# A change to a kernel

A Trainium2 kernel in Tile. Each change is traced through the code before it is run; then its result is given, and at the end why.

## The inputs

From the reference program:

~~~python
kernel_name = 'mk_conv_attn_hybrid_d2_conv_nchw256_1e4387'
~~~

The reference program's inputs, by name, type and shape:

~~~text
x: float32 [4, 256, 64, 64]
L0_conv_w_off: float32 [27, 256, 3, 3]
L0_conv_b_off: float32 [27]
L0_conv_w_conv: float32 [256, 256, 3, 3]
L1_attn_gamma: float32 [256]
L1_attn_beta: float32 [256]
L1_attn_Wq: float32 [256, 256]
L1_attn_Wk: float32 [256, 256]
L1_attn_Wv: float32 [256, 256]
L1_attn_Wg: float32 [256, 256]
L1_attn_bg: float32 [256]
L1_attn_Wo: float32 [256, 256]
L1_attn_bo: float32 [256]
L1_ffn_router_w: float32 [8, 256]
L1_ffn_w1: float32 [8, 256, 256]
L1_ffn_b1: float32 [8, 256]
L1_ffn_w2: float32 [8, 256, 256]
L1_ffn_b2: float32 [8, 256]
~~~

## The kernel

This version passes the check below.

~~~python
import math
from contextlib import ExitStack
import concourse.bass as bass
import concourse.tile as tile
from concourse import mybir
from concourse.masks import make_identity
from concourse._compat import with_exitstack
F32 = mybir.dt.float32
I32 = mybir.dt.int32
AF = mybir.ActivationFunctionType
ALU = mybir.AluOpType
AX = mybir.AxisListType
PSUM = bass.MemoryType.PSUM
DRAM = bass.MemoryType.DRAM
P = 128
B, C, H, W = 4, 256, 64, 64
HW = H * W
NCH = C // P
K2 = 9
NR = HW // P
NOFF = 3 * K2
QUAD = 32
TH, TW = H + 2, W + 3
HEADS, DHEAD = 8, 32
NE = 8
BLK = 512
NT = BLK // P
RB = BLK // W
STEPS = NR * K2
NGB = 8
AHEAD = NGB + 1
LOAD_AHEAD = 6
FIRST = 32
PERIOD = 22
NBLK = HW // BLK
GROUP = 8
EPS = 1e-5
TOK = B * HW
CAP = TOK + BLK
NTILE = (2 * TOK + NE * (BLK - 1)) // BLK
NG = B * NT
ROW = C + 8
ATT_SCALE = 1.0 / math.sqrt(DHEAD) / math.sqrt(HW)
@with_exitstack
def conv_attn_moe_kernel(
    ctx: ExitStack,
    tc: tile.TileContext,
    x: bass.AP,
    w_off: bass.AP,
    b_off: bass.AP,
    w_conv: bass.AP,
    gamma: bass.AP,
    beta: bass.AP,
    wq: bass.AP,
    wk: bass.AP,
    wv: bass.AP,
    wg: bass.AP,
    bg: bass.AP,
    wo: bass.AP,
    bo: bass.AP,
    router_w: bass.AP,
    w1: bass.AP,
    b1: bass.AP,
    w2: bass.AP,
    b2: bass.AP,
    out: bass.AP,
):
    nc = tc.nc
    V, S, T, G = nc.vector, nc.scalar, nc.tensor, nc.gpsimd
    const = ctx.enter_context(tc.tile_pool(name="const", bufs=1))
    dram = ctx.enter_context(tc.tile_pool(name="dram", bufs=1, space=DRAM))
    ident = const.tile([P, P], F32, name="ident")
    make_identity(nc, ident)
    nhalf = const.tile([P, 4], F32, name="nhalf")
    G.memset(nhalf, -0.5)
    def block_diagonal(pool, name, size, value):
        m = pool.tile([P, P], F32, name=name)
        mv = m.rearrange("p (g s) -> p g s", s=size)
        G.memset(m, value)
        G.affine_select(
            out=mv, in_=mv, compare_op=ALU.is_ge, fill=0.0, base=0,
            pattern=[[-size, P // size], [0, size]], channel_multiplier=1,
        )
        G.affine_select(
            out=mv, in_=mv, compare_op=ALU.is_ge, fill=0.0, base=size - 1,
            pattern=[[size, P // size], [0, size]], channel_multiplier=-1,
        )
        return m
    def per_channel(ap, name):
        t = const.tile([P, NCH], F32, name=name)
        with nc.allow_non_contiguous_dma(reason="a small vector, one element per partition"):
            nc.sync.dma_start(t, ap.rearrange("(ch p) -> p ch", p=P))
        return t
    gamma_c = per_channel(gamma, "gamma_c")
    beta_c = per_channel(beta, "beta_c")
    bg_c = per_channel(bg, "bg_c")
    def load_weight(pool, ap, name):
        t = pool.tile([P, NCH, ap.shape[1]], F32, name=name)
        nc.sync.dma_start(t, ap.rearrange("(ch p) o -> p ch o", p=P))
        return t
    def rstd_of(pool, var, n, name, twice=False):
        ve = pool.tile([P, n], F32, name=f"{name}_ve", tag=f"ve{n}")
        if twice:
            V.tensor_scalar(ve, var, 1.0 + EPS, EPS * EPS, ALU.mult, ALU.add)
        else:
            V.tensor_scalar(ve, var, EPS, None, ALU.add)
        r = pool.tile([P, n], F32, name=f"{name}_rstd", tag=f"rstd{n}")
        G.tensor_tensor(r, ve, nhalf[:, :n], ALU.pow)
        return r
    def layernorm(pool, dst, src, name, twice=False):
        st = pool.tile([P, NT, V.BN_STATS_DIM], F32, name=f"{name}_st", tag="ln_st")
        mv = pool.tile([P, NT, V.BN_AGGR_DIM], F32, name=f"{name}_mv", tag="ln_mv")
        for i in range(NT):
            V.bn_stats(st[:, i, :], src[:, i, :])
            V.bn_aggr(mv[:, i, :], st[:, i, :])
        r = rstd_of(pool, mv[:, :, 1], NT, name, twice)
        for i in range(NT):
            V.tensor_scalar(
                dst[:, i, :], src[:, i, :], mv[:, i, 0:1], r[:, i : i + 1],
                ALU.subtract, ALU.mult,
            )
    tables = [dram.tile([TH * TW, 2 * C], F32, name=f"table{b}") for b in range(B)]
    t1 = [
        [dram.tile([BLK, C], F32, name=f"t1_{b}_{j}") for j in range(NBLK)]
        for b in range(B)
    ]
    with ExitStack() as actx:
        aw = actx.enter_context(tc.tile_pool(name="a_w", bufs=1))
        ax = actx.enter_context(tc.tile_pool(name="a_x", bufs=2))
        apad = actx.enter_context(tc.tile_pool(name="a_pad", bufs=2))
        ap_ = actx.enter_context(tc.tile_pool(name="a_params", bufs=2))
        atmp = actx.enter_context(tc.tile_pool(name="a_tmp", bufs=1))
        ag = actx.enter_context(tc.tile_pool(name="a_gather", bufs=NGB))
        asm = actx.enter_context(tc.tile_pool(name="a_sm", bufs=5))
        ast = actx.enter_context(tc.tile_pool(name="a_stage", bufs=2))
        ps_tp = actx.enter_context(tc.tile_pool(name="ps_tp", bufs=4, space=PSUM))
        ps_om = actx.enter_context(tc.tile_pool(name="ps_om", bufs=2, space=PSUM))
        ps_acc = actx.enter_context(tc.tile_pool(name="ps_acc", bufs=2, space=PSUM))
        group_mean = block_diagonal(aw, "group_mean", GROUP, 1.0 / GROUP)
        xraw = {}
        def load_image(b):
            t = ax.tile([P, NCH, HW], F32, name=f"xraw{b}", tag="xraw")
            for ch in range(NCH):
                for h in range(2):
                    cols = slice(h * HW // 2, (h + 1) * HW // 2)
                    nc.sync.dma_start(
                        t[:, ch, cols],
                        x[b, ch * P : (ch + 1) * P].rearrange("p h w -> p (h w)")[:, cols],
                    )
            xraw[b] = t
        load_image(0)
        woff_sb = aw.tile([P, NCH, 3, 3, QUAD], F32, name="woff_sb")
        V.memset(woff_sb, 0.0)
        for ch in range(NCH):
            nc.sync.dma_start(
                woff_sb[:, ch, :, :, :NOFF],
                w_off[ch * P : (ch + 1) * P].rearrange("p (ki kj) o -> p ki kj o", kj=3),
            )
        boff_sb = aw.tile([3 * QUAD, 1], F32, name="boff_sb")
        V.memset(boff_sb, 0.0)
        nc.sync.dma_start(boff_sb[QUAD : QUAD + NOFF], b_off.unsqueeze(1))
        tap_sum = aw.tile([3 * QUAD, NOFF], F32, name="tap_sum")
        for kj in range(3):
            ps = slice(kj * QUAD, (kj + 1) * QUAD)
            V.tensor_copy(tap_sum[ps], ident[ps, kj * QUAD : kj * QUAD + NOFF])
        ocs = [aw.tile([3 * QUAD, RB, W], F32, name=f"oc{n}") for n in range(2)]
        for oc in ocs:
            V.memset(oc, 0.0)
        wconv_sb = aw.tile([P, NCH, K2, C], F32, name="wconv_sb")
        nc.sync.dma_start(wconv_sb, w_conv.rearrange("(ch p) k o -> p ch k o", p=P))
        zeros = aw.tile([P, 4 * C], F32, name="zeros")
        G.memset(zeros, 0.0)
        for b in range(B):
            tv = tables[b].rearrange("(y x) (two c) -> y x two c", x=TW, two=2)
            zv = zeros.rearrange("p (a two c) -> p a two c", a=2, two=2)
            nc.sync.dma_start(tv[0, 1 : W + 1, 0, :], zeros[:W, :C])
            nc.sync.dma_start(tv[H, 1 : W + 1, 1, :], zeros[:W, :C])
            nc.sync.dma_start(tv[H + 1], zv[:TW, 0])
            nc.sync.dma_start(tv[: H + 1, 0], zv[: H + 1, 0])
            nc.sync.dma_start(tv[: H + 1, W + 1 :], zv[: H + 1])
        grid = aw.tile([P, 2, NR, K2], F32, name="grid")
        taps = aw.tile([P, 2, NR, K2], F32, name="taps")
        gi = atmp.tile([P, 2, NR, K2], I32, name="gi", tag="ki32")
        for half in range(2):
            ps = slice(half * 64, half * 64 + 64)
            G.iota(gi[ps, 0], pattern=[[2, NR], [0, K2]], base=half - 1, channel_multiplier=0)
            G.iota(gi[ps, 1], pattern=[[0, NR], [0, K2]], base=-1, channel_multiplier=1)
        V.tensor_copy(grid, gi)
        ti = atmp.tile([P, 2, NR, K2], I32, name="ti", tag="ki32")
        G.iota(ti[:, 0], pattern=[[0, NR], [1, 3], [0, 3]], base=0, channel_multiplier=0)
        G.iota(ti[:, 1], pattern=[[0, NR], [0, 3], [1, 3]], base=0, channel_multiplier=0)
        V.tensor_copy(taps, ti)
        params = {}
        def pieces(b):
            out_ = []
            xr = xraw[b]
            st = asm.tile([P, NCH, NBLK, V.BN_STATS_DIM], F32, name=f"gst{b}", tag="gst", bufs=1)
            mv = asm.tile([P, NCH, V.BN_AGGR_DIM], F32, name=f"gmv{b}", tag="gmv", bufs=2)
            gm = asm.tile([P, NCH], F32, name=f"gm{b}", tag="gm", bufs=2)
            dv = asm.tile([P, NCH], F32, name=f"dv{b}", tag="dv", bufs=2)
            nb = asm.tile([P, NCH], F32, name=f"nb{b}", tag="nb", bufs=2)
            ve = asm.tile([P, NCH], F32, name=f"ve{b}", tag="gve", bufs=2)
            rs = asm.tile([P, NCH], F32, name=f"rs{b}", tag="grs", bufs=2)
            pm = []
            def stats(ch, j):
                V.bn_stats(st[:, ch, j, :], xr[:, ch, j * BLK : (j + 1) * BLK])
                if j == NBLK - 1:
                    V.bn_aggr(mv[:, ch, :], st[:, ch].rearrange("p j s -> p (j s)"))
            def group_of(src):
                pm.append(ps_om.tile([P, NCH], F32, name=f"pm{b}_{len(pm)}", tag="om"))
                T.matmul(pm[-1], group_mean, src, start=True, stop=True)
            def deviations():
                V.tensor_copy(gm, pm[0])
                V.tensor_tensor(dv, mv[:, :, 0], gm, ALU.subtract)
                V.tensor_tensor(dv, dv, dv, ALU.mult)
                V.tensor_tensor(dv, dv, mv[:, :, 1], ALU.add)
            def shift():
                V.scalar_tensor_tensor(nb, gm, -1.0, rs, ALU.mult, ALU.mult)
            n = FIRST
            for ch in range(NCH):
                for j in range(NBLK):
                    out_.append((n, lambda ch=ch, j=j: stats(ch, j)))
                    n += 1
            out_.append((n + 1, lambda: group_of(mv[:, :, 0])))
            out_.append((n + 2, deviations))
            out_.append((n + 3, lambda: group_of(dv)))
            out_.append((n + 4, lambda: V.tensor_scalar(ve, pm[1], EPS, None, ALU.add)))
            out_.append(
                (n + 5, lambda: G.tensor_tensor(rs, ve, nhalf[:, :NCH], ALU.pow))
            )
            out_.append((n + 7, shift))
            n += 8
            xrv = xr.rearrange("p ch (h w) -> p ch h w", w=W)
            tv = tables[b].rearrange("(y x) (two c) -> y x two c", x=TW, two=2)
            om = atmp.tile([P, NR, NOFF], F32, name=f"om{b}", tag="om")
            def block(q):
                y0 = q * RB - 1
                lo, hi = max(y0, 0), min(y0 + RB + 2, H)
                t = {}
                def norm(ch):
                    if ch == 0:
                        t["xs"] = apad.tile(
                            [P, NCH, RB + 2, W], F32, name=f"xs{b}_{q}", tag="xs"
                        )
                        if lo > y0:
                            G.memset(t["xs"][:, :, 0, :], 0.0)
                        if hi < y0 + RB + 2:
                            G.memset(t["xs"][:, :, RB + 1, :], 0.0)
                    S.activation(
                        t["xs"][:, ch, lo - y0 : hi - y0], xrv[:, ch, lo:hi], AF.Identity,
                        bias=nb[:, ch : ch + 1], scale=rs[:, ch : ch + 1],
                    )
                def turn(i):
                    xc = t["xs"][:, :, 1 : RB + 1].rearrange("p ch y x -> p ch (y x)")
                    t["tp"] = ps_tp.tile([P, C], F32, name=f"tpx{b}_{q}_{i}", tag="tp")
                    for ch in range(NCH):
                        T.transpose(
                            t["tp"][:, ch * P : (ch + 1) * P], xc[:, ch, i * P : (i + 1) * P],
                            ident,
                        )
                def leave(i):
                    if i == 0:
                        t["zt"] = ast.tile([P, NT, C], F32, name=f"zt{b}_{q}", tag="zt")
                    zt = t["zt"]
                    S.copy(zt[:, i, :], t["tp"])
                    if i < NT - 1:
                        return
                    for yl in range(2):
                        for two in range(2):
                            yy = q * RB + yl + 1 - two
                            nc.sync.dma_start(
                                tv[yy : yy + RB - 1 : 2, 1 : W + 1, two, :].rearrange(
                                    "t x c -> x t c"
                                ),
                                zt[yl * W : (yl + 1) * W],
                            )
                def rows_of(n):
                    if n == 0:
                        t["po"] = ps_om.tile([3 * QUAD, RB, W], F32, name=f"po{b}_{q}", tag="om")
                    ch, ki = divmod(n, 3)
                    T.matmul(
                        t["po"], woff_sb[:, ch, ki].rearrange("p kj o -> p (kj o)"),
                        t["xs"][:, ch, ki : ki + RB],
                        start=(n == 0), stop=(n == NCH * 3 - 1),
                    )
                oc = ocs[q % 2]
                def shifted(kj):
                    ps = slice(kj * QUAD, (kj + 1) * QUAD)
                    to = slice(max(0, 1 - kj), W - max(0, kj - 1))
                    of = slice(max(0, kj - 1), W - max(0, 1 - kj))
                    S.activation(
                        oc[ps, :, to], t["po"][ps, :, of], AF.Identity, bias=boff_sb[ps]
                    )
                def summed(half):
                    if half == 0:
                        t["pt"] = ps_om.tile([P, NT, NOFF], F32, name=f"pt{b}_{q}", tag="om")
                    ocf = oc.rearrange("p y x -> p (y x)")
                    for i in range(half * 2, half * 2 + 2):
                        T.matmul(
                            t["pt"][:, i, :], ocf[:, i * P : (i + 1) * P], tap_sum,
                            start=True, stop=True,
                        )
                def kept():
                    V.tensor_copy(om[:, q * NT : (q + 1) * NT, :], t["pt"])
                at = n + q * PERIOD
                out_.append((at, lambda: norm(0)))
                out_.append((at + 1, lambda: norm(1)))
                for i in range(NT):
                    out_.append((at + 3 + 4 * i, lambda i=i: turn(i)))
                    out_.append((at + 4 + 4 * i, lambda i=i: leave(i)))
                for m in range(NCH * 3):
                    out_.append((at + 4 + 2 * m + m // 2, lambda m=m: rows_of(m)))
                for kj in range(3):
                    out_.append((at + 18 + kj, lambda kj=kj: shifted(kj)))
                out_.append((at + 22, lambda: summed(0)))
                out_.append((at + 23, lambda: summed(1)))
                out_.append((at + 24, kept))
            for q in range(NBLK):
                block(q)
            n += (NBLK - 1) * PERIOD + 25
            shape = [P, 2, NR, K2]
            t = {}
            def tmp(key, tag, dtype=F32, shape=shape):
                t[key] = atmp.tile(shape, dtype, name=f"{key}{b}", tag=tag)
                return t[key]
            def masked():
                S.activation(
                    tmp("mask", "mask", shape=[P, NR, K2]), om[:, :, 2 * K2 :], AF.Sigmoid
                )
            def placed():
                V.tensor_tensor(
                    tmp("pos", "pos"),
                    om[:, :, : 2 * K2].rearrange("p r (k two) -> p two r k", two=2),
                    grid, ALU.add,
                )
            def indexed():
                p0 = t["p0"]
                params[b] = [ap_.tile([P, NR, K2], I32, name=f"idx{b}", tag="idx")]
                V.tensor_scalar(
                    p0[:, 0], p0[:, 0], float(TW), float(TW + 1), ALU.mult, ALU.add
                )
                V.tensor_tensor(params[b][0], p0[:, 0], p0[:, 1], ALU.add)
            def weighted(corner):
                if corner == 0:
                    params[b].append(
                        ap_.tile([P, 4, NR, K2], F32, name=f"wts{b}", tag="wts")
                    )
                wy, wx = (("hi", "lo")[corner % 2], ("hi", "lo")[corner // 2])
                V.tensor_tensor(params[b][1][:, corner], t[wy][:, 0], t[wx][:, 1], ALU.mult)
            def both(key):
                V.tensor_tensor(t[key][:, 0], t[key][:, 0], t["mask"], ALU.mult)
            for fn in (
                placed,
                lambda: V.tensor_tensor(t["pos"], t["pos"], taps, ALU.add),
                lambda: V.tensor_scalar(t["pos"], t["pos"], -1.0, float(H), ALU.max, ALU.min),
                lambda: V.tensor_copy(tmp("pi", "ki32", I32), t["pos"]),
                lambda: V.tensor_copy(tmp("p0", "p0"), t["pi"]),
                lambda: V.tensor_tensor(tmp("over", "over"), t["p0"], t["pos"], ALU.is_gt),
                lambda: V.tensor_tensor(t["p0"], t["p0"], t["over"], ALU.subtract),
                lambda: V.tensor_tensor(tmp("lo", "over"), t["pos"], t["p0"], ALU.subtract),
                lambda: V.tensor_scalar(
                    tmp("hi", "pos"), t["lo"], -1.0, 1.0, ALU.mult, ALU.add
                ),
                indexed,
                lambda: both("hi"),
                lambda: both("lo"),
                *(lambda c=c: weighted(c) for c in range(4)),
            ):
                out_.append((n, fn))
                n += 1
            out_.append((n - 15, masked))
            assert n <= STEPS - AHEAD, n
            return out_
        def emit(todo):
            for _, fn in sorted(todo, key=lambda p: p[0]):
                fn()
        gs, ss, tps, sTs, accs, outs = {}, {}, {}, {}, {}, {}
        def split(n):
            b, m = divmod(n, STEPS)
            return b, *divmod(m, K2)
        def gather(n):
            b, r, k = split(n)
            gs[n] = ag.tile([P, 4 * C], F32, name=f"g{n}", tag="g")
            G.indirect_dma_start(
                out=gs[n], out_offset=None, in_=tables[b],
                in_offset=bass.IndirectOffsetOnAxis(
                    ap=params[b][0][:, r, k : k + 1], axis=0
                ),
            )
        def corner0(n):
            b, r, k = split(n)
            ss[n] = asm.tile([P, C], F32, name=f"s{n}", tag="s")
            S.activation(
                ss[n], gs[n][:, :C], AF.Copy, scale=params[b][1][:, 0, r, k : k + 1]
            )
        def corners(n):
            b, r, k = split(n)
            g, s = gs.pop(n), ss[n]
            for c in range(1, 4):
                V.scalar_tensor_tensor(
                    s, g[:, c * C : (c + 1) * C], params[b][1][:, c, r, k : k + 1], s,
                    ALU.mult, ALU.add,
                )
        def turned(n):
            s = ss.pop(n)
            tps[n] = ps_tp.tile([P, C], F32, name=f"tps{n}", tag="tp")
            for ch in range(NCH):
                T.transpose(
                    tps[n][:, ch * P : (ch + 1) * P], s[:, ch * P : (ch + 1) * P], ident
                )
        def to_sbuf(n):
            sTs[n] = asm.tile([P, C], F32, name=f"sT{n}", tag="sT")
            S.copy(sTs[n], tps.pop(n))
        def product(n):
            b, r, k = split(n)
            if k == 0:
                accs[n // K2] = ps_acc.tile([P, C], F32, name=f"acc{b}_{r}", tag="acc")
                for ch in range(NCH):
                    T.matmul(
                        accs[n // K2][:, ch * P : (ch + 1) * P],
                        xraw[b][:, ch, r * P : (r + 1) * P], ident,
                        start=(ch == 0), stop=False,
                    )
            sT = sTs.pop(n)
            for ch in range(NCH):
                T.matmul(
                    accs[n // K2], sT[:, ch * P : (ch + 1) * P], wconv_sb[:, ch, k, :],
                    start=False, stop=(k == K2 - 1 and ch == NCH - 1),
                )
        def done(tile_):
            b, r = divmod(tile_, NR)
            if r % NT == 0:
                outs[b] = ast.tile([P, NT, C], F32, name=f"o{b}_{r}", tag="o")
            S.copy(outs[b][:, r % NT, :], accs.pop(tile_))
            if r % NT == NT - 1:
                nc.sync.dma_start(
                    t1[b][r // NT].rearrange("(t p) c -> p t c", p=P), outs[b]
                )
        emit(pieces(0))
        order = {nc.vector.engine, nc.scalar.engine, nc.tensor.engine, nc.gpsimd.engine}
        with tc.manual_schedule(engines=order):
            total = B * STEPS
            for n in range(AHEAD):
                gather(n)
            corner0(0)
            corner0(1)
            corners(0)
            todo = {}
            for n in range(total + 2):
                b, at = divmod(n + LOAD_AHEAD, STEPS)
                if at == 0 or n == 0:
                    if b + 1 < B:
                        load_image(b + 1)
                        for when, fn in pieces(b + 1):
                            todo.setdefault(b * STEPS + when, []).append(fn)
                if n + 2 < total:
                    corner0(n + 2)
                if n + 1 < total:
                    corners(n + 1)
                if n < total:
                    turned(n)
                    to_sbuf(n)
                if 0 < n <= total:
                    product(n - 1)
                if n > 1 and (n - 1) % K2 == 0:
                    done((n - 1) // K2 - 1)
                for fn in todo.pop(n, ()):
                    fn()
                if n + AHEAD < total:
                    gather(n + AHEAD)
    state_pool = ctx.enter_context(tc.tile_pool(name="state", bufs=1))
    state = [
        [state_pool.tile([P, BLK * C // P], F32, name=f"st{b}_{j}") for j in range(NBLK)]
        for b in range(B)
    ]
    def channel_major(b, j):
        return state[b][j].rearrange("p (ch n) -> p ch n", ch=NCH)
    def token_major(b, j):
        return state[b][j].rearrange("p (t c) -> p t c", c=C)
    def transpose_in(psum_pool, src, name):
        for ch in range(NCH):
            tp = psum_pool.tile([P, BLK], F32, name=f"{name}_{ch}", tag="tp")
            for i in range(NT):
                T.transpose(
                    tp[:, i * P : (i + 1) * P], src[:, i, ch * P : (ch + 1) * P], ident
                )
            yield ch, tp
    att_pool = ctx.enter_context(tc.tile_pool(name="att", bufs=1))
    att = att_pool.tile([P, NCH, B, B], F32, name="att")
    def project(psum_pool, w, src, ch, name):
        ps = psum_pool.tile([P, BLK], F32, name=name, tag="mm")
        for ci in range(NCH):
            T.matmul(
                ps, w[:, ci, ch * P : (ch + 1) * P], src[:, ci, :],
                start=(ci == 0), stop=(ci == NCH - 1),
            )
        return ps
    with ExitStack() as bctx:
        bw = bctx.enter_context(tc.tile_pool(name="b_w", bufs=1))
        bt = bctx.enter_context(tc.tile_pool(name="b_t", bufs=3))
        bs = bctx.enter_context(tc.tile_pool(name="b_s", bufs=2))
        bqk = bctx.enter_context(tc.tile_pool(name="b_qk", bufs=2 * B + 3))
        ps_tp = bctx.enter_context(tc.tile_pool(name="ps_tpb", bufs=3, space=PSUM))
        ps_mm = bctx.enter_context(tc.tile_pool(name="ps_mmb", bufs=4, space=PSUM))
        wq_sb = load_weight(bw, wq, "wq_sb")
        wk_sb = load_weight(bw, wk, "wk_sb")
        head_sum = block_diagonal(bw, "head_sum", DHEAD, 1.0)
        parts = bw.tile([P, NCH, B * B, NBLK], F32, name="parts")
        for j in range(NBLK):
            qs, ks = [], []
            for b in range(B):
                t = bt.tile([P, NT, C], F32, name=f"bt{b}_{j}", tag="t")
                nc.sync.dma_start(t, t1[b][j].rearrange("(t p) c -> p t c", p=P))
                layernorm(bs, t, t, f"l1_{b}_{j}", twice=True)
                mn = channel_major(b, j)
                for ch, tp in transpose_in(ps_tp, t, f"tpb{b}_{j}"):
                    S.activation(
                        mn[:, ch, :], tp, AF.Identity,
                        scale=gamma_c[:, ch : ch + 1], bias=beta_c[:, ch : ch + 1],
                    )
                q = bqk.tile([P, NCH, BLK], F32, name=f"q{b}_{j}", tag="qk")
                k = bqk.tile([P, NCH, BLK], F32, name=f"k{b}_{j}", tag="qk")
                for w, dst, n in ((wq_sb, q, "q"), (wk_sb, k, "k")):
                    for ch in range(NCH):
                        S.copy(dst[:, ch, :], project(ps_mm, w, mn, ch, f"p{n}{b}_{j}_{ch}"))
                qs.append(q)
                ks.append(k)
            for s_ in range(B):
                for t_ in range(B):
                    for ch in range(NCH):
                        junk = bs.tile([P, BLK], F32, name=f"junk{s_}{t_}{ch}_{j}", tag="junk")
                        V.scalar_tensor_tensor(
                            junk, qs[s_][:, ch, :], 1.0, ks[t_][:, ch, :],
                            ALU.mult, ALU.mult,
                            accum_out=parts[:, ch, s_ * B + t_, j : j + 1],
                        )
        per_ch = bw.tile([P, NCH, B * B], F32, name="per_ch")
        V.tensor_reduce(per_ch, parts, AX.X, ALU.add)
        pl = ps_mm.tile([P, NCH * B * B], F32, name="pl", tag="mm")
        T.matmul(pl, head_sum, per_ch.rearrange("p ch n -> p (ch n)"), start=True, stop=True)
        rows = NCH * B
        lg = bw.tile([P, rows, B], F32, name="lg")
        V.tensor_scalar(lg, pl.rearrange("p (r t) -> p r t", t=B), ATT_SCALE, None, ALU.mult)
        mx = bw.tile([P, rows], F32, name="mx")
        V.tensor_reduce(mx, lg, AX.X, ALU.max)
        V.tensor_tensor(
            lg, lg, mx.unsqueeze(2).to_broadcast([P, rows, B]), ALU.subtract
        )
        S.activation(lg, lg, AF.Exp)
        V.tensor_reduce(mx, lg, AX.X, ALU.add)
        V.reciprocal(mx, mx)
        V.tensor_tensor(
            att.rearrange("p ch s t -> p (ch s) t"), lg,
            mx.unsqueeze(2).to_broadcast([P, rows, B]), ALU.mult,
        )
    xs_rows = dram.tile([NE * CAP + BLK, ROW], F32, name="xs_rows")
    ys_rows = dram.tile([2 * TOK, C], F32, name="ys_rows")
    route_pool = ctx.enter_context(tc.tile_pool(name="route", bufs=1))
    gates = route_pool.tile([P, NBLK, 2, NG], F32, name="gates")
    rank_i = route_pool.tile([P, NE], I32, name="rank_i")
    G.iota(rank_i, pattern=[[-1, NE]], base=NE, channel_multiplier=0)
    rank = route_pool.tile([P, NE], F32, name="rank")
    V.tensor_copy(rank, rank_i)
    base0_i = route_pool.tile([P, NE], I32, name="base0_i")
    G.iota(base0_i, pattern=[[CAP, NE]], base=0, channel_multiplier=0)
    base0 = route_pool.tile([P, NE], F32, name="base0")
    V.tensor_copy(base0, base0_i)
    ones = route_pool.tile([P, P], F32, name="ones")
    G.memset(ones, 1.0)
    earlier = route_pool.tile([P, P], F32, name="earlier")
    G.memset(earlier, 1.0)
    G.affine_select(
        out=earlier, in_=earlier, compare_op=ALU.is_gt, fill=0.0, base=0,
        pattern=[[1, P]], channel_multiplier=-1,
    )
    place_i = route_pool.tile([P, NT], I32, name="place_i")
    G.iota(place_i, pattern=[[1, NT]], base=0, channel_multiplier=NT)
    place = route_pool.tile([P, NT, ROW - C], F32, name="place")
    G.memset(place, 0.0)
    V.tensor_copy(place[:, :, 0], place_i)
    def over_experts(ap):
        return ap.unsqueeze(2).to_broadcast([P, NG, NE])
    def over_tiles(ap):
        return ap.unsqueeze(1).to_broadcast([P, NG, NE])
    def first_max(pool, lg, name, which):
        m = pool.tile([P, NG], F32, name=f"m{which}_{name}", tag=f"top_m{which}")
        V.tensor_reduce(m, lg, AX.X, ALU.max)
        oh = pool.tile([P, NG, NE], F32, name=f"oh{which}_{name}", tag=f"top_oh{which}", bufs=1)
        V.tensor_tensor(oh, lg, over_experts(m), ALU.is_equal)
        V.tensor_tensor(oh, oh, over_tiles(rank), ALU.mult)
        mr = pool.tile([P, NG], F32, name=f"mr{which}_{name}", tag=f"top_mr{which}")
        V.tensor_reduce(mr, oh, AX.X, ALU.max)
        V.tensor_tensor(oh, oh, over_experts(mr), ALU.is_equal)
        return m, oh, mr
    with ExitStack() as bctx:
        bw = bctx.enter_context(tc.tile_pool(name="d_w", bufs=1))
        bt = bctx.enter_context(tc.tile_pool(name="d_t", bufs=2))
        bv = bctx.enter_context(tc.tile_pool(name="d_v", bufs=B))
        bu = bctx.enter_context(tc.tile_pool(name="d_u", bufs=B + 1))
        bs = bctx.enter_context(tc.tile_pool(name="d_s", bufs=2))
        ps_mm = bctx.enter_context(tc.tile_pool(name="ps_mmd", bufs=2, space=PSUM))
        ps_o = bctx.enter_context(tc.tile_pool(name="ps_od", bufs=2, space=PSUM))
        ps_tp = bctx.enter_context(tc.tile_pool(name="ps_tpd", bufs=2, space=PSUM))
        ps_s = bctx.enter_context(tc.tile_pool(name="ps_sd", bufs=1, space=PSUM))
        wv_sb = load_weight(bw, wv, "wv_sb")
        wg_sb = load_weight(bw, wg, "wg_sb")
        wo_sb = load_weight(bw, wo, "wo_sb")
        rw_sb = load_weight(bw, router_w, "rw_sb")
        bo_sb = bw.tile([P, C], F32, name="bo_sb")
        nc.sync.dma_start(bo_sb, bo.partition_broadcast(P))
        ts, vs, gs, os_, pos_, lns, us, uTs, lTs, pls, bases = {}, {}, {}, {}, {}, {}, {}, {}, {}, {}, {}
        bases[-1] = base0
        def value(j, b):
            v = vs[j, b] = bv.tile([P, NCH, BLK], F32, name=f"v{b}_{j}", tag="v")
            for ch in range(NCH):
                S.copy(
                    v[:, ch, :],
                    project(ps_mm, wv_sb, channel_major(b, j), ch, f"pv{b}_{j}_{ch}"),
                )
        def gate(j, b):
            g = gs[j, b] = bt.tile([P, NCH, BLK], F32, name=f"gate{b}_{j}", tag="g")
            for ch in range(NCH):
                S.activation(
                    g[:, ch, :],
                    project(ps_mm, wg_sb, channel_major(b, j), ch, f"pg{b}_{j}_{ch}"),
                    AF.Sigmoid, bias=bg_c[:, ch : ch + 1],
                )
        def residual(j, b):
            for i in range(0, NT, 2):
                t = ts[j, b, i] = bt.tile(
                    [P, 2, C], F32, name=f"dt{b}_{j}_{i}", tag="t", bufs=3
                )
                nc.sync.dma_start(
                    t, t1[b][j][i * P : (i + 2) * P].rearrange("(t p) c -> p t c", p=P)
                )
                V.tensor_tensor(t, t, bo_sb.unsqueeze(1).to_broadcast([P, 2, C]), ALU.add)
        def mix0(j, b):
            o = os_[j, b] = bt.tile([P, NCH, BLK], F32, name=f"mix{b}_{j}", tag="o")
            for ch in range(NCH):
                S.activation(o[:, ch, :], vs[j, 0][:, ch, :], AF.Copy, scale=att[:, ch, b, 0:1])
        def mix(j, b):
            o, g = os_[j, b], gs.pop((j, b))
            for ch in range(NCH):
                for t_ in range(1, B):
                    V.scalar_tensor_tensor(
                        o[:, ch, :], vs[j, t_][:, ch, :], att[:, ch, b, t_ : t_ + 1],
                        o[:, ch, :], ALU.mult, ALU.add,
                    )
                V.tensor_tensor(o[:, ch, :], o[:, ch, :], g[:, ch, :], ALU.mult)
        def output(j, b):
            o = os_.pop((j, b))
            for i in range(0, NT, 2):
                po = ps_o.tile([P, 2, C], F32, name=f"po{b}_{j}_{i}", tag="po")
                pos_[j, b, i] = po
                for n in range(2):
                    for ch in range(NCH):
                        T.matmul(
                            po[:, n, :], o[:, ch, (i + n) * P : (i + n + 1) * P],
                            wo_sb[:, ch, :], start=(ch == 0), stop=(ch == NCH - 1),
                        )
        def added(j, b):
            t2 = token_major(b, j)
            for i in range(0, NT, 2):
                V.tensor_tensor(
                    t2[:, i : i + 2, :], pos_.pop((j, b, i)), ts.pop((j, b, i)), ALU.add
                )
        def stats(j, b):
            t2 = token_major(b, j)
            st = bs.tile([P, NT, V.BN_STATS_DIM], F32, name=f"l3st{b}_{j}", tag="ln_st")
            mv = bs.tile([P, NT, V.BN_AGGR_DIM], F32, name=f"l3mv{b}_{j}", tag="ln_mv")
            for i in range(NT):
                V.bn_stats(st[:, i, :], t2[:, i, :])
                V.bn_aggr(mv[:, i, :], st[:, i, :])
            r = rstd_of(bs, mv[:, :, 1], NT, f"l3_{b}_{j}")
            nb = bs.tile([P, NT], F32, name=f"l3nb{b}_{j}", tag="ln_nb")
            V.scalar_tensor_tensor(nb, mv[:, :, 0], -1.0, r, ALU.mult, ALU.mult)
            lns[j, b] = r, nb
            u = us[j, b] = bu.tile([P, NT, ROW], F32, name=f"u{b}_{j}", tag="u")
            V.tensor_scalar(
                u[:, :, C:], place, float((b * NBLK + j) * BLK), None, ALU.add
            )
        def normed(j, b):
            t2, u = token_major(b, j), us[j, b]
            r, nb = lns.pop((j, b))
            for i in range(NT):
                S.activation(
                    u[:, i, :C], t2[:, i, :], AF.Identity,
                    bias=nb[:, i : i + 1], scale=r[:, i : i + 1],
                )
        def turned(j, b):
            uT = uTs[j, b] = bt.tile([P, NCH, BLK], F32, name=f"uT{b}_{j}", tag="uT", bufs=1)
            for ch, tp in transpose_in(ps_tp, us[j, b], f"tpu{b}_{j}"):
                S.copy(uT[:, ch, :], tp)
        def logits(j, b):
            uT = uTs.pop((j, b))
            pr = ps_s.tile([NE, BLK], F32, name=f"pr{b}_{j}", tag="small")
            for ch in range(NCH):
                T.matmul(
                    pr, rw_sb[:, ch, :], uT[:, ch, :], start=(ch == 0), stop=(ch == NCH - 1),
                )
            lTs[j, b] = bs.tile([NE, BLK], F32, name=f"lT{b}_{j}", tag="lT", bufs=1)
            S.copy(lTs[j, b], pr)
        def logits_back(j, b):
            lT = lTs.pop((j, b))
            if b == 0:
                pls[j] = ps_s.tile([P, NG, NE], F32, name=f"pl{j}", tag="pl")
            for i in range(NT):
                T.transpose(
                    pls[j][:, b * NT + i, :], lT[:, i * P : (i + 1) * P], ident[:NE, :NE]
                )
        picked = {}
        def pick(j):
            lg = bs.tile([P, NG, NE], F32, name=f"lg{j}", tag="lg", bufs=1)
            V.tensor_copy(lg, pls.pop(j))
            m1, oh1, mr1 = first_max(bs, lg, f"{j}", 1)
            V.scalar_tensor_tensor(lg, oh1, -3.0e38, lg, ALU.mult, ALU.add)
            m2, oh2, _ = first_max(bs, lg, f"{j}", 2)
            dl = bs.tile([P, NG], F32, name=f"dl{j}", tag="dl")
            V.tensor_tensor(dl, m1, m2, ALU.subtract)
            S.activation(gates[:, j, 0], dl, AF.Sigmoid)
            S.activation(gates[:, j, 1], dl, AF.Sigmoid, scale=-1.0)
            for b in range(B):
                S.copy(us[j, b][:, :, C + 1], mr1[:, b * NT : (b + 1) * NT])
            c = bs.tile([P, NG, NE], F32, name=f"c{j}", tag="c", bufs=1)
            V.tensor_tensor(c, oh1, oh2, ALU.add)
            steps = [c]
            ex = bs.tile([P, NG + 1, NE], F32, name=f"ex{j}", tag="ex", bufs=1)
            V.memset(ex[:, 0, :], 0.0)
            d = 1
            while d < NG:
                if 2 * d < NG:
                    to = bs.tile([P, NG, NE], F32, name=f"pf{j}_{d}", tag="pf", bufs=2)
                else:
                    to = ex[:, 1:, :]
                V.tensor_copy(to[:, :d, :], steps[-1][:, :d, :])
                V.tensor_tensor(
                    to[:, d:, :], steps[-1][:, d:, :], steps[-1][:, : NG - d, :], ALU.add
                )
                steps.append(to)
                d *= 2
            picked[j] = c, ex, oh1, oh2
        def count(j):
            c, ex, oh1, oh2 = picked[j]
            pp = ps_s.tile([P, NG + 1, NE], F32, name=f"pp{j}", tag="small")
            T.matmul(pp, ones, ex, start=True, stop=False)
            T.matmul(pp[:, :NG, :], earlier, c, start=False, stop=True)
            picked[j] = pp, oh1, oh2
        waiting = []
        def placed(j):
            pp, oh1, oh2 = picked.pop(j)
            base = bases[j - 1]
            pos = bs.tile([P, NG, NE], F32, name=f"pos{j}", tag="lg", bufs=1)
            V.tensor_tensor(pos, pp[:, :NG, :], over_tiles(base), ALU.add)
            after = bs.tile([P, NE], F32, name=f"base{j}", tag="base")
            V.tensor_tensor(after, pp[:, NG, :], base, ALU.add)
            bases[j] = after
            slots = bs.tile([P, 2, NG], I32, name=f"slots{j}", tag="slots")
            for k, oh in enumerate((oh1, oh2)):
                V.tensor_tensor(oh, oh, pos, ALU.mult)
                row = bs.tile([P, NG], F32, name=f"row{j}_{k}", tag="row")
                V.tensor_reduce(row, oh, AX.X, ALU.add)
                V.tensor_copy(slots[:, k], row)
            waiting.extend((us[j, n // NT], slots, n, k) for n in range(NG) for k in range(2))
        def scatter(most):
            for _ in range(min(most, len(waiting))):
                u, slots, n, k = waiting.pop(0)
                s = G.indirect_dma_start(
                    out=xs_rows,
                    out_offset=bass.IndirectOffsetOnAxis(ap=slots[:, k, n : n + 1], axis=0),
                    in_=u[:, n % NT, :], in_offset=None,
                )
                tc.declare_no_dep(s.ins, group="scatter", reason="disjoint rows")
                tc.add_to_no_dep_group("scatter", s.ins)
        def tick(j, n):
            if j < NBLK:
                if n < 4:
                    value(j, n)
            if j > 0:
                if n == 0:
                    stats(j - 1, 3)
                    logits_back(j - 1, 2)
                elif n == 1:
                    normed(j - 1, 3)
                    turned(j - 1, 3)
                elif n == 2:
                    logits(j - 1, 3)
                elif n == 3:
                    logits_back(j - 1, 3)
                    pick(j - 1)
                elif n == 5:
                    count(j - 1)
                elif n == 6:
                    placed(j - 1)
            if j < NBLK:
                if n == 0:
                    residual(j, 0)
                elif n == 4:
                    gate(j, 0)
                    mix0(j, 0)
                elif n == 5:
                    gate(j, 1)
                    mix0(j, 1)
                    mix(j, 0)
                elif n == 7:
                    output(j, 0)
                    mix(j, 1)
                elif n == 8:
                    gate(j, 2)
                    mix0(j, 2)
                    added(j, 0)
                    stats(j, 0)
                    residual(j, 1)
                elif n == 9:
                    output(j, 1)
                    normed(j, 0)
                    mix(j, 2)
                elif n == 10:
                    gate(j, 3)
                    mix0(j, 3)
                    turned(j, 0)
                    added(j, 1)
                    stats(j, 1)
                    residual(j, 2)
                elif n == 11:
                    output(j, 2)
                    logits(j, 0)
                    normed(j, 1)
                    mix(j, 3)
                elif n == 12:
                    turned(j, 1)
                    logits_back(j, 0)
                    added(j, 2)
                    stats(j, 2)
                    residual(j, 3)
                elif n == 13:
                    output(j, 3)
                    logits(j, 1)
                    normed(j, 2)
                elif n == 14:
                    turned(j, 2)
                    logits_back(j, 1)
                elif n == 15:
                    logits(j, 2)
                    added(j, 3)
            if n >= 6:
                scatter(3)
        order = {nc.vector.engine, nc.scalar.engine, nc.tensor.engine}
        with tc.manual_schedule(engines=order):
            for j in range(NBLK):
                for n in range(16):
                    tick(j, n)
            for n in range(7):
                tick(NBLK, n)
            scatter(len(waiting))
        base = bases[NBLK - 1]
        ends = route_pool.tile([P, NE], I32, name="ends")
        V.tensor_copy(ends, base)
        V.tensor_tensor(base, base, base0, ALU.subtract)
        nt = route_pool.tile([P, NE], I32, name="nt")
        V.tensor_scalar(base, base, float(BLK - 1), None, ALU.add)
        V.tensor_copy(nt, base)
        V.tensor_single_scalar(nt, nt, BLK.bit_length() - 1, ALU.arith_shift_right)
    plan = ctx.enter_context(tc.tile_pool(name="plan", bufs=1))
    no_rows = plan.tile([P, NT, ROW], F32, name="no_rows")
    G.memset(no_rows, 0.0)
    V.tensor_scalar(no_rows[:, :, C], place_i, float(TOK), None, ALU.add)
    ntf = plan.tile([P, NE], F32, name="ntf")
    V.tensor_copy(ntf, nt)
    cum = plan.tile([P, NE], F32, name="cum")
    V.tensor_copy(cum[:, 0:1], ntf[:, 0:1])
    for e in range(1, NE):
        V.tensor_tensor(
            cum[:, e : e + 1], cum[:, e - 1 : e], ntf[:, e : e + 1], ALU.add
        )
    tile_i = plan.tile([P, NTILE], I32, name="tile_i")
    G.iota(tile_i, pattern=[[1, NTILE]], base=0, channel_multiplier=0)
    tile_f = plan.tile([P, NTILE], F32, name="tile_f")
    V.tensor_copy(tile_f, tile_i)
    past = plan.tile([P, NTILE, NE], F32, name="past")
    V.tensor_tensor(
        past, tile_f.unsqueeze(2).to_broadcast([P, NTILE, NE]),
        cum.unsqueeze(1).to_broadcast([P, NTILE, NE]), ALU.is_ge,
    )
    ef = plan.tile([P, NTILE], F32, name="ef")
    V.tensor_reduce(ef, past, AX.X, ALU.add)
    V.tensor_tensor(
        past, past, ntf.unsqueeze(1).to_broadcast([P, NTILE, NE]), ALU.mult
    )
    off = plan.tile([P, NTILE], F32, name="off")
    V.tensor_reduce(off, past, AX.X, ALU.add)
    V.tensor_tensor(off, tile_f, off, ALU.subtract)
    V.tensor_scalar(off, off, float(BLK), None, ALU.mult)
    V.scalar_tensor_tensor(off, ef, float(CAP), off, ALU.mult, ALU.add)
    V.tensor_scalar(off, off, float(NE * CAP), None, ALU.min)
    V.tensor_scalar(ef, ef, float(NE - 1), None, ALU.min)
    tile_row = plan.tile([P, NTILE], I32, name="tile_row")
    V.tensor_copy(tile_row, off)
    tile_e = plan.tile([P, NTILE], I32, name="tile_e")
    V.tensor_copy(tile_e, ef)
    tile_rank = plan.tile([P, NTILE], F32, name="tile_rank")
    V.tensor_scalar(tile_rank, ef, -1.0, float(NE), ALU.mult, ALU.add)
    mw = ctx.enter_context(tc.tile_pool(name="m_w", bufs=3))
    mt = ctx.enter_context(tc.tile_pool(name="m_t", bufs=3))
    ps_tp = ctx.enter_context(tc.tile_pool(name="ps_tpm", bufs=3, space=PSUM))
    ps_h = ctx.enter_context(tc.tile_pool(name="ps_hm", bufs=2, space=PSUM))
    ps_y = ctx.enter_context(tc.tile_pool(name="ps_ym", bufs=3, space=PSUM))
    def fetch(q):
        e = nc.sync.value_load(tile_e[0:1, q : q + 1], min_val=0, max_val=NE - 1)
        row = nc.sync.value_load(tile_row[0:1, q : q + 1], min_val=0, max_val=NE * CAP)
        xt = mt.tile([P, NT, ROW], F32, name=f"xt{q}", tag="xt", bufs=4)
        nc.sync.dma_start(
            xt, xs_rows[bass.ds(row, BLK)].rearrange("(p t) c -> p t c", p=P)
        )
        w1_sb = mw.tile([P, NCH, C], F32, name=f"w1_{q}", tag="w1")
        w2_sb = mw.tile([P, NCH, C], F32, name=f"w2_{q}", tag="w2")
        for w, dst in ((w1, w1_sb), (w2, w2_sb)):
            nc.sync.dma_start(
                dst, w[bass.ds(e, 1)].rearrange("e (ch p) o -> p (e ch) o", p=P)
            )
        b1_sb = mw.tile([P, NCH, 1], F32, name=f"b1_{q}", tag="b1")
        with nc.allow_non_contiguous_dma(reason="a small vector, one element per partition"):
            nc.sync.dma_start(
                b1_sb, b1.rearrange("(ch p) e -> p ch e", p=P)[:, :, bass.ds(e, 1)]
            )
        b2_sb = mw.tile([P, C], F32, name=f"b2_{q}", tag="b2")
        nc.sync.dma_start(b2_sb, b2[bass.ds(e, 1)].to_broadcast([P, C]))
        return xt, w1_sb, w2_sb, b1_sb, b2_sb
    def expert(q, xt, w1_sb, w2_sb, b1_sb, b2_sb):
        xT = mt.tile([P, NCH, BLK], F32, name=f"xT{q}", tag="xT", bufs=2)
        for ch, tp in transpose_in(ps_tp, xt, f"tpx{q}"):
            V.tensor_copy(xT[:, ch, :], tp)
        second = mt.tile([P, NT], F32, name=f"second{q}", tag="second")
        V.tensor_scalar(
            second, xt[:, :, C + 1], tile_rank[:, q : q + 1], float(TOK),
            ALU.not_equal, ALU.mult,
        )
        to = mt.tile([P, NT], I32, name=f"to{q}", tag="to")
        V.tensor_tensor(to, second, xt[:, :, C], ALU.add)
        hT = mt.tile([P, NCH, BLK], F32, name=f"hT{q}", tag="hT", bufs=2)
        for f in range(NCH):
            ph = ps_h.tile([P, BLK], F32, name=f"ph{q}_{f}", tag="h")
            for ch in range(NCH):
                T.matmul(
                    ph, w1_sb[:, ch, f * P : (f + 1) * P], xT[:, ch, :],
                    start=(ch == 0), stop=(ch == NCH - 1),
                )
            S.activation(hT[:, f, :], ph, AF.Gelu, bias=b1_sb[:, f])
        y = mt.tile([P, NT, C], F32, name=f"y{q}", tag="y")
        for i in range(0, NT, 2):
            py = ps_y.tile([P, 2, C], F32, name=f"py{q}_{i}", tag="y")
            for n in range(2):
                for f in range(NCH):
                    T.matmul(
                        py[:, n, :], hT[:, f, (i + n) * P : (i + n + 1) * P],
                        w2_sb[:, f, :], start=(f == 0), stop=(f == NCH - 1),
                    )
            V.tensor_tensor(
                y[:, i : i + 2, :], py, b2_sb.unsqueeze(1).to_broadcast([P, 2, C]), ALU.add
            )
            V.tensor_tensor(
                y[:, i : i + 2, :], y[:, i : i + 2, :], xt[:, i : i + 2, :C], ALU.add
            )
        for i in range(NT):
            s = G.indirect_dma_start(
                out=ys_rows,
                out_offset=bass.IndirectOffsetOnAxis(ap=to[:, i : i + 1], axis=0),
                in_=y[:, i, :], in_offset=None,
                bounds_check=2 * TOK - 1, oob_is_err=False,
            )
            tc.declare_no_dep(s.ins, group="results", reason="disjoint rows")
            tc.add_to_no_dep_group("results", s.ins)
    for e in range(NE + 1):
        end = NE * CAP
        if e < NE:
            end = nc.sync.value_load(
                ends[0:1, e : e + 1], min_val=e * CAP, max_val=e * CAP + TOK
            )
        s = nc.sync.dma_start(
            xs_rows[bass.ds(end, BLK)].rearrange("(p t) c -> p t c", p=P), no_rows
        )
        tc.declare_no_dep(s.ins, group="scatter", reason="disjoint rows")
        tc.add_to_no_dep_group("scatter", s.ins)
    with tc.manual_schedule(engines={nc.sync.engine}):
        fetched = [fetch(q) for q in range(2)]
        for q in range(NTILE):
            if q + 2 < NTILE:
                fetched.append(fetch(q + 2))
            expert(q, *fetched[q])
    yv = ys_rows.rearrange("(k b j p t) c -> k b j p t c", k=2, b=B, j=NBLK, p=P)
    for j in range(NBLK):
        for b in range(B):
            r = token_major(b, j)
            for k in range(2):
                yk = mt.tile([P, NT, C], F32, name=f"yk{b}_{j}_{k}", tag="y")
                nc.sync.dma_start(yk, yv[k, b, j])
                for i in range(NT):
                    n = b * NT + i
                    V.scalar_tensor_tensor(
                        r[:, i, :], yk[:, i, :], gates[:, j, k, n : n + 1], r[:, i, :],
                        ALU.mult, ALU.add,
                    )
            for ch, tp in transpose_in(ps_tp, r, f"tpo{b}_{j}"):
                oT = mt.tile([P, BLK], F32, name=f"oT{b}_{j}_{ch}", tag="oT")
                S.copy(oT, tp)
                nc.sync.dma_start(
                    out[b, ch * P : (ch + 1) * P].rearrange("p h w -> p (h w)")[
                        :, j * BLK : (j + 1) * BLK
                    ],
                    oT,
                )
def kernel(**inputs):
    import numpy as np
    import concourse.bacc as bacc
    from concourse.bass_utils import run_bass_kernel_spmd
    a = {n: np.asarray(v) for n, v in inputs.items()}
    laid = {
        "x": a["x"],
        "w_off": a["L0_conv_w_off"].transpose(1, 2, 3, 0).reshape(C, K2, NOFF),
        "b_off": a["L0_conv_b_off"],
        "w_conv": a["L0_conv_w_conv"].transpose(1, 2, 3, 0).reshape(C, K2, C),
        "gamma": a["L1_attn_gamma"],
        "beta": a["L1_attn_beta"],
        "wq": a["L1_attn_Wq"],
        "wk": a["L1_attn_Wk"],
        "wv": a["L1_attn_Wv"],
        "wg": a["L1_attn_Wg"],
        "bg": a["L1_attn_bg"],
        "wo": a["L1_attn_Wo"],
        "bo": a["L1_attn_bo"],
        "router_w": a["L1_ffn_router_w"].T,
        "w1": a["L1_ffn_w1"],
        "b1": a["L1_ffn_b1"].T,
        "w2": a["L1_ffn_w2"],
        "b2": a["L1_ffn_b2"],
    }
    nc = bacc.Bacc("TRN2", target_bir_lowering=False, num_devices=1)
    arrays, args = {}, []
    for name, v in laid.items():
        v = np.ascontiguousarray(v)
        arrays[f"in_{name}"] = v
        args.append(
            nc.dram_tensor(f"in_{name}", v.shape, mybir.dt.from_np(v.dtype), kind="ExternalInput").ap()
        )
    args.append(nc.dram_tensor("out_0", (B, C, H, W), F32, kind="ExternalOutput").ap())
    with tile.TileContext(nc) as tc:
        conv_attn_moe_kernel(tc, *args)
    r = run_bass_kernel_spmd(nc, [arrays], core_ids=[0])
    return r.results[0]["out_0"]
~~~

## The check

Each version is built for the chip and then run in the instruction-level simulator with its race detector on. The run must end, and the outputs must be finite and agree with the reference within bounds. A version can fail by a data race, a semaphore race, a deadlock, NaN or inf, wrong values, a read of memory that it has not written, or a refusal by the build. The simulator fills memory that was never written with NaN and refuses most reads of bytes that still belong to an earlier tile. Tile gives a tile its slot at its first write; tiles of one tag take their slots in the order in which the code first writes them, while other ready work may be reordered; a deadlock over slots is found when the kernel is built.

## Change 1, to the kernel above

~~~diff
--- before.py
+++ after.py
@@ -98,6 +98,14 @@
         t = pool.tile([P, NCH, ap.shape[1]], F32, name=name)
         nc.sync.dma_start(t, ap.rearrange("(ch p) o -> p ch o", p=P))
         return t
+    issued = []
+    def in_turn(ins, others):
+        for other in others:
+            tc.add_manual_dep(
+                ins.ins, other.ins.name,
+                mybir.DependencyInfo(mybir.DependencyClass.NoSync, mybir.DependencyReason.DATA),
+                reason="order of issue",
+            )
     def rstd_of(pool, var, n, name, twice=False):
         ve = pool.tile([P, n], F32, name=f"{name}_ve", tag=f"ve{n}")
         if twice:
@@ -105,7 +113,7 @@
         else:
             V.tensor_scalar(ve, var, EPS, None, ALU.add)
         r = pool.tile([P, n], F32, name=f"{name}_rstd", tag=f"rstd{n}")
-        G.tensor_tensor(r, ve, nhalf[:, :n], ALU.pow)
+        issued.append(G.tensor_tensor(r, ve, nhalf[:, :n], ALU.pow))
         return r
     def layernorm(pool, dst, src, name, twice=False):
         st = pool.tile([P, NT, V.BN_STATS_DIM], F32, name=f"{name}_st", tag="ln_st")
@@ -672,6 +680,8 @@
                 V.bn_stats(st[:, i, :], t2[:, i, :])
                 V.bn_aggr(mv[:, i, :], st[:, i, :])
             r = rstd_of(bs, mv[:, :, 1], NT, f"l3_{b}_{j}")
+            in_turn(issued[-1], scattered)
+            scattered.clear()
             nb = bs.tile([P, NT], F32, name=f"l3nb{b}_{j}", tag="ln_nb")
             V.scalar_tensor_tensor(nb, mv[:, :, 0], -1.0, r, ALU.mult, ALU.mult)
             lns[j, b] = r, nb
@@ -746,6 +756,7 @@
             T.matmul(pp[:, :NG, :], earlier, c, start=False, stop=True)
             picked[j] = pp, oh1, oh2
         waiting = []
+        scattered = []
         def placed(j):
             pp, oh1, oh2 = picked.pop(j)
             base = bases[j - 1]
@@ -769,6 +780,8 @@
                     out_offset=bass.IndirectOffsetOnAxis(ap=slots[:, k, n : n + 1], axis=0),
                     in_=u[:, n % NT, :], in_offset=None,
                 )
+                in_turn(s, issued[-1:])
+                scattered.append(s)
                 tc.declare_no_dep(s.ins, group="scatter", reason="disjoint rows")
                 tc.add_to_no_dep_group("scatter", s.ins)
         def tick(j, n):
~~~

### Trace

**Step 1. The diff, hunk by hunk.**
- Hunk 1 adds the list `issued` and `in_turn(ins, others)`. The helper records a NoSync edge from `ins` to each other instruction's name. No buffer is touched.
- Hunk 2 changes `rstd_of` so that the result of the GpSimd `pow` is appended to `issued`. Operands are unchanged.
- Hunk 3, in the routing phase's `stats`, ties the new `pow` behind everything in `scattered`, then clears that list.
- Hunk 4 adds `scattered = []`.
- Hunk 5, in `scatter`, ties each scatter behind `issued[-1:]` and appends it to `scattered`. Tag `u` (pool `d_u`, `bufs=B + 1` = 5) is touched indirectly, because its slots are released by scatters.

**Step 2. Names and types.** Is `scattered` bound before use? `stats` is a closure called from `tick`, and `tick` first runs after `scattered = []`. Is `issued[-1]` the right instruction in `stats`? `rstd_of` appends immediately before the read, so it is this block's `pow`. `s.ins` is already used on the scatter, and the `pow` is built by the same engine object. At the first scatter `issued` is non-empty. These points close.

**Step 3. Kind of edge.** Both ends sit on GpSimd: the `pow`, and the scatter issued from the GpSimd queue. A NoSync edge orders issue only and no data depends on it. `nb` still reads `r` under Tile's own dependency, and `slots` and `u` keep theirs. No race comes from the added edges, since no ordering is removed. Every edge leads from a later traced instruction to an earlier one, so the edges alone form no cycle. The open question is their combination with slot waits.

**Step 4. Which engines are held in code order.** `order = {nc.vector.engine, nc.scalar.engine, nc.tensor.engine}` leaves GpSimd out. Before the change a scatter could therefore issue ahead of its place in the code. Does the passing version need that? This requires counting.

**Step 5. Scatter counts.** NG = B*NT = 16, so `placed` adds 16*2 = 32 entries at n == 6. `scatter(3)` runs for n = 6..15, which is 10 calls and 30 scatters.
- j=1: 32 added, 30 issued, 2 left.
- j=2: 34 present, 30 issued, 4 left.
- In general 2j are left after row j, so row j starts with 2(j-1) left over. Row 7 starts with 12.

Within row j, the cumulative count at the end of tick n is 3(n-5): 3, 6, 9, 12, 15, 18, 21 for n = 6..12.

**Step 6. Slot demands of tag `u`.** The first write of u(j,b) is `V.tensor_scalar(u[:, :, C:], place, ...)`, in `stats`, after `rstd_of` and `nb`. With 5 slots, tile number 4j+b needs tile 4j+b-5 released. A release needs all eight scatters of that tile (4 values of n, 2 of k).
- u(j,0), tick 8: needs u(j-2,3), that is 2(j-1) scatters of row j.
- u(j,1), tick 10: needs u(j-1,0), that is 2(j-1)+8.
- u(j,2), tick 12: needs u(j-1,1), that is 2(j-1)+16.
- u(j,3), tick (j+1,0): needs u(j-1,2), that is 2(j-1)+24.

**Step 7. Which scatters can issue before each write.** A scatter is tied to the latest traced `pow`. The `pow` of u(j,b) does not wait for u(j,b), because `ve` and the `pow` precede the write. The next block's `pow` does wait: its `ve` is on VectorE, later in the fixed order. Hence u(j,b) may rely only on scatters traced before the next `stats`.
- u(j,0): up to tick 9, 12 scatters.
- u(j,1): up to tick 11, 18 scatters.
- u(j,2): up to tick 15, 30 scatters.
- u(j,3): 30 plus ticks 6 and 7 of the next row, 36 scatters.

**Step 8. Early and middle rows.**
- Row 1: needs 0, 8, 16, 24 against 12, 18, 30, 36. All fit.
- Row 4: needs 6, 14, 22, 30. All fit.
- Row 6: needs 10, 18, 26, 34. u(6,1) fits exactly: the 18th scatter is traced in tick (6,11), behind pow(6,1).

**Step 9. Last row.** Row 7 needs 12, 20, 28, and 36 for the fourth. The first fits exactly with 12. The second needs 20 where 18 are available. Entries 1 to 12 are the leftovers (the last half of u(5,2) and all of u(5,3)), and entries 13 to 20 belong to u(6,0). Ticks 10 and 11 trace 13 to 18. Entries 19 and 20 are traced by `scatter(3)` at the end of tick (7,12). That tick has already run `stats(j, 2)`, so `issued[-1:]` is pow(7,2).

**Step 10. The cycle.**
- The VectorE write of u(7,1) waits for a free slot of `u`.
- Live tiles are u(6,0), u(6,1), u(6,2), u(6,3) and u(7,0). Only scatters 1 to 18 may issue, and u(6,0) is the nearest to release, short of 19 and 20.
- Scatters 19 and 20 wait for pow(7,2) through `in_turn(s, issued[-1:])`.
- pow(7,2) reads `ve` of `stats(7, 2)`, a VectorE instruction.
- That instruction stands behind the write of u(7,1) in the manual order.

Could another tile free a slot? u(6,1) needs entries 21 to 28, and u(7,0) is not even placed. Could GpSimd issue 19 early, as it did before? The new edge forbids exactly that. The cycle does not depend on timing.

**Step 11. Remaining places.** The `pow` edges from `scattered` add a further restraint, but pow(7,1) waits only for scatters through tick 9, which are all free to issue. In the tail, `scatter(len(waiting))` follows the last `stats`, so nothing more is tied ahead there. SBUF and PSUM sizes do not change.

**Step 12. Weighing.** The edges look harmless because they all point backwards. The passing code, however, let GpSimd run scatters ahead of code order to free `u` slots, and the shortfall of two scatters at row 7 turns that into a closed ring. The forecast is a deadlock over the slots of `u`, met while the kernel is built. The remaining doubt is how the builder treats the NoSync edge during scheduling.

Verdict before the run: it deadlocks (chance of passing: 9 in 100).

### Result

The version deadlocked.

~~~text
DeadlockException: Deadlock detected!
Tile dt3_7_2_26869 (needed by I-26870, InstDMACopy from kernel.py::641) is waiting for a slot of tag 't' of pool 'd_t' (bufs=3); all of that tag's slots are held by dt2_7_0_26777, dt2_7_2_26780, dt3_7_0_26866.
Tile u1_7_26775 (needed by I-26776, InstTensorScalarPtr from kernel.py::689) is waiting for a slot of tag 'u' of pool 'd_u' (bufs=5); all of that tag's slots are held by u0_6_26171, u0_7_26684, u1_6_26262, u2_6_26351, u3_6_26463.
If the tiles on a line above must be live at the same time, raise bufs= for their tag or give some of them another tag.
  line 1058, in kernel: with tile.TileContext(nc) as tc:
~~~

## Trying a fix

Steps 9 and 10 found it: u1_7 waits in pool d_u, bufs=5, while u0_6 still holds a slot for scatters 19 and 20, tied behind pow(7,2). The backlog from scatter(3), 30 issued of 32 added, must go; the edges stay.

~~~diff
--- before.py
+++ after.py
@@ -857,5 +857,5 @@
                     added(j, 3)
             if n >= 6:
-                scatter(3)
+                scatter(4)
         order = {nc.vector.engine, nc.scalar.engine, nc.tensor.engine}
         with tc.manual_schedule(engines=order):
~~~

Up to 40 scatters can be traced per row, so the 32 are gone by tick 13 and nothing is left over. The writes of u(j,0) to u(j,3) then need 0, 8, 16 and 24 and have 16, 24, 32 and 32. No tile grows. The slots of tag slots also free earlier. The remaining risk is a fault in the NoSync edges that the deadlock hid, since the build had not reached the simulator. Chance of passing: 88 in 100.

The patched version passed the check.

The run confirms that emptying the queue in every row lets the build finish with both kinds of edge in place. It does not show timing, and the patched version was not run on a chip. The patch cures the fault for the check. It gives up the pace of three scatters per tick: the 32 are spent by tick 13. A sixth slot in `d_u` also fits by the counts, but its space is untested.

## Why change 1 failed

The deciding rule comes from the code and the message: the release of a slot must not be ordered behind the write that waits for it. The passing kernel has the same backlog, but GpSimd is outside `order`, and no edge there held a scatter back until a later block's `pow`. The `t` line is likely a consequence: `added(7, 2)`, later on VectorE, cannot release its `dt` tiles.

On a chip. The build stops while the instructions are being ordered, so no program exists and nothing reaches a chip.

The trace in hindsight. The forecast was right, and steps 9 and 10 decided it. Recounted, the backlog 2(j-1), the exact fits at u(6,1) and u(7,0), and the five live tiles agree with the code and the message. The result settles step 12's doubt: the NoSync edge does bind the scheduler, and the ring stops the build. The trace did not foresee the waiting `t` tile, which the same stall likely explains. The patched version showed no second fault behind the first.

To carry over. When order-of-issue edges are added on an engine that was free to reorder, count for each pool slot whether the instructions that release it are now tied behind work that follows the waiting write, and count through the last row where a backlog grows.
